# A change to a kernel

A Trainium2 kernel in raw Bass. Each change is traced through the code before it is run; then its result is given, and at the end why.

## The inputs

From the reference program:

~~~python
kernel_name = 'mk_gnn_preln_d2_gnn_r64_96c50f'
~~~

The reference program's inputs, by name, type and shape:

~~~text
x: float32 [50000, 128]
src: int32 [12500]
dst: int32 [12500]
edge_attr_128: float32 [12500, 128]
edge_weight1: float32 [12500, 1]
L0_gnn_W_in: float32 [128, 128]
L0_gnn_b_in: float32 [128]
L0_gnn_Wq: float32 [2, 128, 128]
L0_gnn_bq: float32 [2, 128]
L0_gnn_Wk: float32 [2, 128, 128]
L0_gnn_bk: float32 [2, 128]
L0_gnn_Wv: float32 [2, 128, 128]
L0_gnn_bv: float32 [2, 128]
L0_gnn_We: float32 [2, 1, 128]
L0_gnn_Wskip: float32 [2, 128, 128]
L0_gnn_bskip: float32 [2, 128]
L0_gnn_Wbeta: float32 [2, 384, 1]
L0_gnn_bn_gamma: float32 [2, 128]
L0_gnn_bn_beta: float32 [2, 128]
L1_gnn_u: float32 [64, 128]
L1_gnn_W1a: float32 [256, 256]
L1_gnn_b1a: float32 [256]
L1_gnn_W1b: float32 [256, 128]
L1_gnn_b1b: float32 [128]
L1_gnn_W2a: float32 [384, 256]
L1_gnn_b2a: float32 [256]
L1_gnn_W2b: float32 [256, 128]
L1_gnn_b2b: float32 [128]
~~~

## The kernel

This version passes the check below. Parts that the changes do not touch are left out, as marked.

~~~python
from collections import namedtuple
from contextlib import ExitStack, contextmanager
import concourse.bass as bass
from concourse import mybir
ALU = mybir.AluOpType
ACT = mybir.ActivationFunctionType
F32 = mybir.dt.float32
I32 = mybir.dt.int32
NODES, EDGES, D, HEADS, LAYERS = 50000, 12500, 128, 4, 2
HD = D // HEADS
TILE, TILES = 125, 4
CH = TILE * TILES
NCHUNK, ECHUNK = NODES // CH, EDGES // CH
# ... lines 14 to 16 left out
MAPW = 16
NOWHERE = 1 << 20
AHEAD = 16
def Group(**named):
    return namedtuple("Group", named)(**named)
def made(k):
    return k + AHEAD + 1
def pipeline(eng, n, unroll, stages, peel=0):
# ... lines 25 to 27 left out
        for lag, stage in stages:
# ... lines 29 to 40 left out
def phase(nc, name):
    sems, begin = [], []
    def sem(n, at=0):
        sems.append(nc.alloc_semaphore(f"{name}_{n}"))
# ... lines 45 to 47 left out
    def start(eng):
        for s, at in begin:
            eng.sem_inc(s, at)
# ... lines 51 to 62 left out
def hold(sp, seen, sem, value):
    sp.wait_ge(sem, value)
    sp.sem_inc(seen, 1)
def rows_of(table, row0):
    return table[bass.ds(row0, CH), :].rearrange("(p j) f -> p (j f)", j=TILES)
def cols_of(table, col0, n=CH):
    return table[:, bass.ds(col0, n)]
# ... lines 70 to 75 left out
def move_rows(eng, out, in_, sem, n=16):
    eng.dma_start(out[0:SPLIT], in_[0:SPLIT]).then_inc(sem, n)
    eng.dma_start(out[SPLIT:TILE], in_[SPLIT:TILE]).then_inc(sem, n)
def flat(buf, q):
    return buf[:, q].rearrange("p j f -> p (j f)")
def tile_cols(t, j, ordered):
    return t[:, j:CH:TILES] if ordered else t[:, j * TILE:(j + 1) * TILE]
def by_tile(ps):
    return ps[:, 0:CH].rearrange("f (j p) -> f j p", j=TILES)
def in_order(t, ordered):
    return t.rearrange("f (p j) -> f j p", j=TILES) if ordered else t.rearrange("f (j p) -> f j p", j=TILES)
def prepare(nc, a, w, scratch):
    with phase(nc, "prep") as ph, nc.Block() as block:
        loaded, ones_made, pool_made = ph.count("loaded"), ph.count("ones_made"), ph.count("pool_made")
# ... lines 90 to 106 left out
        ps = ph.ps("small")
# ... lines 108 to 111 left out
            def load(dst, src):
                sp.dma_start(dst, src).then_inc(loaded, 16)
                n_loads.append(1)
# ... lines 115 to 174 left out
        def _(dve):
# ... lines 176 to 201 left out
            dve.sem_inc(dve_made, 99 - n)
        @block.tensor
        def _(pe):
            pe.wait_ge(loaded, all_loaded)
# ... lines 206 to 208 left out
            last.then_inc(pe_made, 1)
# ... lines 210 to 213 left out
            for h in range(2):
                last = pe.matmul(psg[:, 300 + h:301 + h], w2u[:, h * 128:(h + 1) * 128], ucol[:], start=True, stop=True)
            last.then_inc(pe_made, 1)
def norm_stats(dve, x, st, stats_made):
    for j in range(x.shape[1]):
        last = dve.bn_stats(st[:, j], x[:, j])
    last.then_inc(stats_made, 1)
def norm_aggr(dve, st, mv, stats_seen, aggr_made):
    dve.sem_inc(stats_seen, 1)
    for j in range(st.shape[1]):
        last = dve.bn_aggr(mv[:, j], st[:, j])
    last.then_inc(aggr_made, 1)
def norm_bias(dve, nb, mv, rstd, sem):
    dve.scalar_tensor_tensor(out=nb, in0=mv[:, :, 0], scalar=-1.0, in1=rstd, op0=ALU.mult, op1=ALU.mult).then_inc(sem, 1)
def norm_relu(act, xn, x, rstd, nb, sem):
    for j in range(x.shape[1]):
        last = act.activation(xn[:, j], x[:, j], ACT.Relu, bias=nb[:, j:j + 1], scale=rstd[:, j:j + 1])
    last.then_inc(sem, 1)
def to_T(pe, ps, rows, ident, sem):
    for j in range(TILES):
        last = pe.transpose(ps[:, j * TILE:(j + 1) * TILE], rows[:, j], ident[0:TILE, 0:TILE])
    last.then_inc(sem, 1)
def to_rows(pe, ps, t, ident, ordered, sem):
# ... lines 237 to 339 stand in the diff
                    pe.wait_ge(m.xn, made(k))
                    pe.wait_ge(m.h0, made(k - 2))
                    to_T(pe, psT[q % 2], xn[:, q % 2], w.ident, m.xT)
                def first(k, q, r):
                    pe.wait_ge(m.h0, made(k))
# ... lines 345 to 370 stand in the diff
        agg = ph.sb("agg", [128, 3, 2])
        sq = ph.sb("sq", [128, 3])
        tmp = ph.sb("tmp", [128, 8])
        rs = ph.sb("rs", [128, 4])
        ratio = EDGES / NODES
        @block.vector
        def _(dve):
            n = 0
# ... lines 379 to 383 left out
            after(dve.bn_aggr(agg[:, 0], w.ystats[:]))
            after(dve.bn_aggr(agg[:, 1], w.wends[:]))
            after(dve.bn_aggr(agg[:, 2], w.ends[:]))
            after(dve.tensor_tensor(sq[:], agg[:, :, 0], agg[:, :, 0], ALU.mult))
            after(dve.tensor_tensor(sq[:], sq[:], agg[:, :, 1], ALU.add))
            after(dve.tensor_tensor(tmp[:, 0:1], agg[:, 1, 0:1], agg[:, 2, 0:1], ALU.subtract))
            after(dve.scalar_tensor_tensor(out=tmp[:, 1:2], in0=tmp[:, 0:1], scalar=ratio, in1=agg[:, 0, 0:1], op0=ALU.mult, op1=ALU.add))
# ... lines 391 to 396 left out
            after(dve.tensor_tensor(w.bn[:, 0:1], w.gamma[:, l:l + 1], rs[:, 1:2], ALU.mult))
            after(dve.tensor_tensor(tmp[:, 6:7], tmp[:, 1:2], w.bn[:, 0:1], ALU.mult))
            after(dve.tensor_tensor(w.bn[:, 1:2], w.beta[:, l:l + 1], tmp[:, 6:7], ALU.subtract))
        @block.gpsimd
        def _(pool):
            pool.wait_ge(done, 12)
            pool.tensor_tensor(rs[:, 1:2], rs[:, 0:1], w.power[:, 0:1], ALU.pow).then_inc(pool_done, 1)
def dense_second(nc, a, w, scratch):
    U = 8
    with phase(nc, "second") as ph:
        yin = ph.sb("yin", [128, U, CH])
        hin = ph.sb("hin", [128, U, CH])
        act1 = ph.sb("act1", [128, 2, CH])
        h2 = ph.sb("h2", [128, U, CH])
        rows = ph.sb("rows", [TILE, U, TILES, D])
        sig = ph.sb("sig", [128, 2, CH])
        y = ph.sb("y", [128, U, CH])
        psR = [ph.ps(f"psR{s}") for s in range(2)]
        psX = [ph.ps(f"psX{s}") for s in range(2)]
# ... lines 416 to 426 stand in the diff
                    hold(sp, ph.seen, m.h2, made(2 * t + 1 - U))
                    sp.dma_start(pair_cols(hin, q), cols_of(scratch.hT, t * 2 * CH, 2 * CH)).then_inc(h_loaded[q], 16)
                def store_rows(t, q, r):
                    hold(sp, ph.seen, m.rows, made(2 * t + 1))
                    dst = pair_rows(scratch.h2, t * 2 * CH)
                    sp.dma_start(dst[0:SPLIT], pair(rows, q)[0:SPLIT]).then_inc(rows_stored[q], 16)
                    sp.dma_start(dst[SPLIT:TILE], pair(rows, q)[SPLIT:TILE]).then_inc(rows_stored2[q], 16)
                def store_y(t, q, r):
# ... lines 435 to 440 stand in the diff
            @block.scalar
            def _(act):
                def bn(k, q, r):
                    act.wait_ge(y_loaded[q // 2], 16 * r + 16)
                    act.wait_ge(m.h2, made(k - 2))
                    act.activation(act1[:, q % 2], yin[:, q], ACT.Relu, bias=w.bn[:, 1:2], scale=w.bn[:, 0:1]).then_inc(m.bn, 1)
                def make_rows(k, q, r):
                    act.wait_ge(m.turned, made(k))
                    act.wait_ge(rows_stored[q // 2], 16 * r + 16)
                    act.wait_ge(rows_stored2[q // 2], 16 * r + 16)
                    act.copy(flat(rows, q), psR[q % 2][0:TILE]).then_inc(m.rows, 1)
                def make_sig(k, q, r):
                    act.wait_ge(m.xz, made(k))
# ... lines 454 to 461 stand in the diff
                    dve.wait_ge(m.xz, made(k - U))
                    dve.tensor_tensor(h2[:, q], act1[:, q % 2], hin[:, q], ALU.add).then_inc(m.h2, 1)
                def make_y(k, q, r):
                    dve.wait_ge(m.sig, made(k))
                    dve.wait_ge(m.ystats, made(k - U))
                    dve.wait_ge(y_stored[q // 2], 16 * r + 16)
                    dve.scalar_tensor_tensor(out=y[:, q], in0=psX[q % 2][:, 0:CH], scalar=w.bskip[:, 1:2],
                                             in1=sig[:, q % 2], op0=ALU.add, op1=ALU.mult).then_inc(m.y, 1)
# ... lines 470 to 476 stand in the diff
                    pe.wait_ge(m.rows, made(k - 2))
                    to_rows(pe, psR[q % 2], h2[:, q], w.ident, False, m.turned)
                def skip(k, q, r):
                    pe.wait_ge(m.h2, made(k))
                    pe.wait_ge(m.y, made(k - 2))
                    pe.matmul(psZ[q % 2][:, 0:CH], w.gate_h[:, 1], h2[:, q], start=True, stop=True)
                    pe.matmul(psX[q % 2][:, 0:CH], w.Wskip[:, 1], h2[:, q], start=True, stop=True).then_inc(m.xz, 1)
                pipeline(pe, NCHUNK, U, [(2, skip), (2, turn)])
def dense_last(nc, a, w, scratch, out):
    U = 8
    with phase(nc, "last") as ph:
# ... lines 488 to 493 left out
        xn = ph.sb("xn", [TILE, 2, TILES, D])
        st = ph.sb("st", [TILE, 4, TILES, 6])
        mv = ph.sb("mv", [TILE, 4, TILES, 2])
        ve = ph.sb("ve", [TILE, 4, TILES])
        rstd = ph.sb("rstd", [TILE, 4, TILES])
        nb = ph.sb("nb", [TILE, 4, TILES])
# ... lines 500 to 502 left out
        psR, psT = ([ph.ps(f"{n}{s}") for s in range(2)] for n in ("psR", "psT"))
        psH = [ph.ps(f"psH{h}") for h in range(2)]
        psO = [ph.ps(f"psO{s}") for s in range(2)]
        y_loaded, x_loaded = ph.loaded("y_loaded", 4), ph.loaded("x_loaded", 4)
# ... lines 507 to 510 left out
        with nc.Block() as block:
            @block.sync
            def _(sp):
                ph.start(sp)
                def load(t, q, r):
                    hold(sp, ph.seen, m.bn, made(2 * t + 1 - U))
                    sp.dma_start(pair_cols(yin, q), cols_of(scratch.yT, t * 2 * CH, 2 * CH)).then_inc(y_loaded[q], 16)
                    hold(sp, ph.seen, m.xh, made(2 * t + 1 - U))
                    move_rows(sp, pair(hin, q), pair_rows(scratch.h2, t * 2 * CH), x_loaded[q])
                    move_rows(sp, pair(xin, q), pair_rows(a["x"], t * 2 * CH), x_loaded[q])
# ... lines 521 to 540 left out
                def make_xn(k, q, r):
                    act.wait_ge(m.nb, made(k))
                    act.wait_ge(m.xT, made(k - 2))
                    norm_relu(act, xn[:, q % 2], x1[:, q], rstd[:, q % 4], nb[:, q % 4], m.xn)
# ... lines 545 to 579 left out
                def stats(k, q, r):
                    dve.wait_ge(m.x1, made(k))
                    dve.wait_ge(m.aggr, made(k - 4))
                    norm_stats(dve, x1[:, q], st[:, q % 4], m.stats)
                def aggr(k, q, r):
                    dve.wait_ge(m.stats, made(k))
                    dve.wait_ge(m.xn, made(k - 4))
                    norm_aggr(dve, st[:, q % 4], mv[:, q % 4], m.seen, m.aggr)
                def bias(k, q, r):
                    dve.wait_ge(m.rstd, made(k))
                    dve.wait_ge(m.xn, made(k - 4))
                    norm_bias(dve, nb[:, q % 4], mv[:, q % 4], rstd[:, q % 4], m.nb)
# ... lines 592 to 603 left out
            def _(pe):
                def turn(k, q, r):
                    pe.wait_ge(m.bn, made(k))
                    pe.wait_ge(m.x1, made(k - 2))
                    to_rows(pe, psR[q % 2], act1[:, q % 2], w.ident, False, m.turned)
                def turn_back(k, q, r):
                    pe.wait_ge(m.xn, made(k))
                    pe.wait_ge(m.g, made(k - 2))
                    to_T(pe, psT[q % 2], xn[:, q % 2], w.ident, m.xT)
                def hidden(k, q, r):
# ... lines 614 to 616 left out
                    for h in range(2):
                        last = pe.matmul(psH[h][:, 0:CH], w.W2a[:, 0, h * 128:(h + 1) * 128], g[:, q % 2], start=True, stop=True)
                    last.then_inc(m.hidden, 1)
                def output(k, q, r):
# ... lines 621 to 623 left out
                    for j in range(TILES):
                        for h in range(2):
                            last = pe.matmul(psO[q % 2][0:TILE, j * D:(j + 1) * D], tile_cols(hid[:, q % 4, h], j, False), w.W2b[:, h],
                                             start=(h == 0), stop=(h == 1))
                    last.then_inc(m.o_ps, 1)
                pipeline(pe, NCHUNK, U, [(1, turn), (8, hidden), (6, turn_back), (10, output)])
def by_edge(t):
    return t.rearrange("f (p j) -> f j p", j=TILES)
def edge_window(scratch, col0):
    return scratch.dst_pad[0:1, bass.ds(col0, CH + 2)].to_broadcast([128, CH + 2])
def index_slot(table, e0):
    return table[bass.ds(e0, CH)].rearrange("(p j) -> p j", j=TILES)
def gather(pool, seen, rows, table, index, sem):
    pool.sem_inc(seen, 1)
    for j in range(TILES):
        pool.indirect_dma_start(rows[:, j], None, table, bass.IndirectOffsetOnAxis(index[:, j:j + 1], 0),
                                bounds_check=table.shape[0] - 1, oob_is_err=False).then_inc(sem, 16)
def scatter_ends(pool, seen, table, rows, index, sem):
    pool.sem_inc(seen, 1)
# ... lines 643 to 793 stand in the diff
    with phase(nc, f"att{l}") as ph:
        hd, hs = ph.sb("hd", [128, U, CH]), ph.sb("hs", [128, U, CH])
        ew = ph.sb("ew", [1, U, CH])
        win = ph.sb("win", [128, U, CH + 2], I32)
        qs, prod = ph.sb("qs", [128, 2, CH]), ph.sb("prod", [128, 2, CH])
        cont, apart = ph.sb("cont", [128, U, CH + 1]), ph.sb("apart", [128, 2, CH])
        mx = ph.sb("mx", [128, 2, CH + 1])
# ... lines 801 to 805 left out
        psQ, psK, psA, psX, psZ = (ph.ps(n) for n in ("psQ", "psK", "psA", "psX", "psZ"))
        psV = [ph.ps(f"psV{s}") for s in range(2)]
        in_loaded = ph.loaded("in_loaded", U)
        idx = ph.sb("idx", [TILE, U, TILES], I32)
        idx_loaded, moved = ph.loaded("idx_loaded", U), ph.loaded("moved", U)
        if l == 0:
            er = ph.sb("er", [TILE, U, TILES, MAPW], I32)
        else:
            rows = ph.sb("rows", [TILE, U, TILES, D])
            psT = ph.ps("psT")
# ... lines 816 to 819 left out
        with nc.Block() as block:
            @block.sync
            def _(sp):
                ph.start(sp)
                def load_index(k, q, r):
                    hold(sp, ph.seen, m.xT if l else m.scattered, made(k - U))
                    sp.dma_start(idx[:, q], index_slot(scratch.src_row if l else scratch.end_index, k * CH)).then_inc(idx_loaded[q], 16)
                    if l == 0:
                        sp.dma_start(er[:, q].rearrange("p j w -> p (j w)"), scratch.edge_row[bass.ds(k * CH, CH), :].rearrange(
                            "(p j) w -> p (j w)", j=TILES)).then_inc(idx_loaded[q], 16)
                def load(k, q, r):
                    hold(sp, ph.seen, m.gated, made(k - U))
                    sp.dma_start(hd[:, q], cols_of(scratch.hdT, k * CH)).then_inc(in_loaded[q], 16)
# ... lines 833 to 846 left out
                def turn(k, q, r):
                    pe.wait_ge(moved[q], 16 * TILES * (r + 1))
                    pe.wait_ge(m.hs, made(k - 1))
                    to_T(pe, psT, rows[:, q], w.ident, m.xT)
# ... lines 851 to 867 left out
                def skip(k, q, r):
                    pe.wait_ge(m.dx, made(k - 1))
                    pe.wait_ge(m.th, made(k - 1))
                    pe.matmul(psX[:, 0:CH], w.Wskip[:, l], hd[:, q], start=True, stop=True)
                    pe.matmul(psZ[:, 0:CH], w.gate_h[:, l], hd[:, q], start=True, stop=False).then_inc(m.xz, 1)
# ... lines 873 to 878 left out
                def fetch(k, q, r):
                    pool.wait_ge(idx_loaded[q], 16 * r + 16)
                    pool.wait_ge(m.xT, made(k - U))
                    gather(pool, ph.seen, rows[:, q], scratch.h2, idx[:, q], moved[q])
# ... lines 883 to 997 left out
    U = 6
    with phase(nc, f"upd{l}") as ph:
        yn, hd, yw = (ph.sb(n, [128, U, CH]) for n in ("yn", "hd", "yw"))
        xd = ph.sb("xd", [TILE, U, TILES, D])
        win = ph.sb("win", [128, U, CH + 2], I32)
        cont = ph.sb("cont", [128, U, CH])
        yb, act1, actw, sig, yw2, ywn = (ph.sb(n, [128, 2, CH]) for n in ("yb", "act1", "actw", "sig", "yw2", "ywn"))
        hn, hw = ph.sb("hn", [128, U, CH]), ph.sb("hw", [128, U, CH])
        rows = ph.sb("rows", [TILE, U, TILES, D])
        psR = [ph.ps(f"psR{s}") for s in range(2)]
        psX = [ph.ps(f"psX{s}") for s in range(2)]
        psZ = [ph.ps(f"psZ{s}") for s in range(2)]
# ... lines 1010 to 1013 left out
        table = scratch.h2 if l == 0 else scratch.x1
# ... lines 1015 to 1102 left out
def edge_last(nc, a, w, scratch, out):
    U = 4
    N2 = 2 * TILES
    with phase(nc, "elast") as ph:
        si, ends = (ph.sb(n, [TILE, U, TILES], I32) for n in ("si", "ends"))
# ... lines 1108 to 1110 left out
        xn = ph.sb("xn", [TILE, 2, N2, D])
        st = ph.sb("st", [TILE, U, N2, 6])
        mv = ph.sb("mv", [TILE, U, N2, 2])
        ve = ph.sb("ve", [TILE, U, N2])
        rstd, nb = ph.sb("rstd", [TILE, U, N2]), ph.sb("nb", [TILE, U, N2])
        g = ph.sb("g", [128, U, 2, CH])
        eT = ph.sb("eT", [128, 2, CH])
        win = ph.sb("win", [128, U, CH + 2], I32)
        cont, cnt = ph.sb("cont", [128, 2, CH]), ph.sb("cnt", [128, 2, CH])
# ... lines 1120 to 1125 left out
        psT = [ph.ps(f"psT{s}") for s in range(2)]
# ... lines 1127 to 1129 left out
        idx_loaded, ends_loaded, x_loaded, ea_loaded, run_loaded = (
            ph.loaded(n, U) for n in ("idx_loaded", "ends_loaded", "x_loaded", "ea_loaded", "run_loaded"))
        moved, placed = ph.loaded("moved", U), ph.loaded("placed", U)
# ... lines 1133 to 1135 left out
        per = 16 * TILES
        with nc.Block() as block:
# ... lines 1138 to 1159 left out
                def fetch(k, q, r):
                    pool.wait_ge(idx_loaded[q], 16 * r + 16)
                    pool.wait_ge(m.xn, made(k - U))
                    gather(pool, ph.seen, x[:, q, TILES:N2], scratch.x1, si[:, q], moved[q])
# ... lines 1164 to 1187 left out
                def stats(k, q, r):
                    dve.wait_ge(moved[q], per * r + per)
                    dve.wait_ge(x_loaded[q], 16 * r + 16)
                    dve.wait_ge(m.aggr, made(k - U))
                    norm_stats(dve, x[:, q], st[:, q], m.stats)
                def aggr(k, q, r):
                    dve.wait_ge(m.stats, made(k))
                    dve.wait_ge(m.xn, made(k - U))
                    norm_aggr(dve, st[:, q], mv[:, q], m.aggr_seen, m.aggr)
                def bias(k, q, r):
                    dve.wait_ge(m.rstd, made(k))
                    dve.wait_ge(m.xn, made(k - U))
                    norm_bias(dve, nb[:, q], mv[:, q], rstd[:, q], m.nb)
# ... lines 1201 to 1282 left out
            def _(act):
                def make_xn(k, q, r):
                    act.wait_ge(m.nb, made(k))
                    act.wait_ge(m.xT, made(k - 2))
                    norm_relu(act, xn[:, q % 2], x[:, q], rstd[:, q], nb[:, q], m.xn)
# ... lines 1288 to 1292 left out
                def make_msg(k, q, r):
                    act.wait_ge(m.psm, made(k))
                    act.wait_ge(m.tot, made(k - 2))
                    act.activation(msg[:, q % 2], psM[:, 0:CH], ACT.Identity, bias=w.b1b[:, 0:1]).then_inc(m.msg, 1)
                def make_eT(k, q, r):
                    act.wait_ge(m.eaT, made(k))
                    act.wait_ge(m.hidden, made(k - 2))
                    act.activation(by_edge(eT[:, q % 2]), by_tile(psT[0]), ACT.Identity).then_inc(m.eT, 1)
                def half(k, q, r):
                    act.wait_ge(m.hidden, made(k))
                    act.wait_ge(m.psm, made(k - 2))
                    act.activation(hid[:, q % 2, 0], psH[0][:, 0:CH], ACT.Relu, bias=w.b1a[:, 0:1]).then_inc(m.hid0, 1)
                def half2(k, q, r):
                    act.wait_ge(m.hidden2, made(k))
                    act.wait_ge(m.o_ps, made(k - 2))
                    act.activation(hid2[:, q % 2, 0], psG[0][:, 0:CH], ACT.Relu, bias=w.b2u[:, 0:1]).then_inc(m.hid20, 1)
                pipeline(act, ECHUNK, U, [(3, make_g), (2, make_xn), (4, make_msg), (3, make_eT), (5, half2), (3, half)])
def program(nc, a, out):
    dram = lambda n, s, d=F32: nc.dram_tensor(n, s, d, kind="Internal").ap()
    scratch = Group(
        dst_pad=dram("dst_pad", (1, EDGES + 2), I32), end_index=dram("end_index", (EDGES,), I32),
        node_map=dram("node_map", (NODES, MAPW), I32), edge_row=dram("edge_row", (EDGES, MAPW), I32),
        src_row=dram("src_row", (EDGES,), I32),
        hT=dram("hT", (128, NODES)), yT=dram("yT", (128, NODES)),
        h2=dram("h2_rows", (NODES + EDGES, D)), x1=dram("x1_rows", (NODES + EDGES, D)),
        xd=dram("xd_rows", (EDGES, D)), x1d=dram("x1d_rows", (EDGES, D)),
        hdT=dram("hdT", (128, EDGES)), hsT=dram("hsT", (128, EDGES)), ydT=dram("ydT", (128, EDGES)),
        ywT=dram("ywT", (128, EDGES)))
    with ExitStack() as ctx:
        sb = lambda n, s, d=F32: ctx.enter_context(nc.sbuf_tensor(n, s, d))
        L = LAYERS
        w = Group(
            W_in=sb("W_in", [128, D]), Wq=sb("Wq", [128, L, D]), Wk=sb("Wk", [128, L, D]), Wv=sb("Wv", [128, L, D]),
            Wskip=sb("Wskip", [128, L, D]), We=sb("We", [1, L, D]), gate_h=sb("gate_h", [128, L, D]),
            gate_out=sb("gate_out", [128, L, D]), heads=sb("heads", [128, D]), ident=sb("ident", [128, 128]),
            W1a=sb("W1a", [128, 2, 256]), W1b=sb("W1b", [128, 2, D]), W2a=sb("W2a", [128, 2, 256]),
            W2b=sb("W2b", [128, 2, D]), b_in=sb("b_in", [128, 1]), bq=sb("bq", [128, L]), bk=sb("bk", [128, L]),
            bv=sb("bv", [128, L]), bskip=sb("bskip", [128, L]), gamma=sb("gamma", [128, L]), beta=sb("beta", [128, L]),
            gate_b=sb("gate_b", [128, L]), gate_bh=sb("gate_bh", [128, L]), b1a=sb("b1a", [128, 2]),
            b1b=sb("b1b", [128, 1]), b2u=sb("b2u", [128, 2]), b2b=sb("b2b", [TILE, D]),
            power=sb("power", [128, 2 * TILES]), eps=sb("eps", [128, 2 * TILES]), two=sb("two", [128, 1]),
# ... lines 1334 to 1342 stand in the diff
        attention(nc, a, w, scratch, 1)
        batch_norm_params(nc, w, 1)
        edge_update(nc, a, w, scratch, 1)
        dense_last(nc, a, w, scratch, out)
        edge_last(nc, a, w, scratch, out)
_INS = ['x', 'src', 'dst', 'edge_attr_128', 'edge_weight1', 'L0_gnn_W_in', 'L0_gnn_b_in', 'L0_gnn_Wq', 'L0_gnn_bq',
        'L0_gnn_Wk', 'L0_gnn_bk', 'L0_gnn_Wv', 'L0_gnn_bv', 'L0_gnn_We', 'L0_gnn_Wskip', 'L0_gnn_bskip',
        'L0_gnn_Wbeta', 'L0_gnn_bn_gamma', 'L0_gnn_bn_beta', 'L1_gnn_u', 'L1_gnn_W1a', 'L1_gnn_b1a', 'L1_gnn_W1b',
# ... lines 1351 to 1365 left out
~~~

## The check

Each version is built for the chip and then run in the instruction-level simulator with its race detector on. The run must end, and the outputs must be finite and agree with the reference within bounds. A version can fail by a data race, a semaphore race, a deadlock, NaN or inf, wrong values, a read of memory that it has not written, or a refusal by the build. The simulator fills memory that was never written with NaN and refuses most reads of bytes that still belong to an earlier tile.

## Change 1, to the kernel above

~~~diff
--- before.py
+++ after.py
@@ -237,103 +237,138 @@
     for j in range(TILES):
         last = pe.transpose(ps[0:TILE, j * D:(j + 1) * D], tile_cols(t, j, ordered), ident[:])
     last.then_inc(sem, 1)
-def dense_first(nc, a, w, scratch):
-    U = 4
+def first_layer_in(nc, a, w, scratch):
+    U, DST, SRC = 6, 4, 5
+    chunks = NCHUNK + 2 * ECHUNK
     with phase(nc, "first") as ph:
+        index = ph.sb("index", [TILE, 2, TILES], I32)
         x = ph.sb("x", [TILE, U, TILES, D])
         xn = ph.sb("xn", [TILE, 2, TILES, D])
         st = ph.sb("st", [TILE, 2, TILES, 6])
-        mv = ph.sb("mv", [TILE, 2, TILES, 2])
-        ve = ph.sb("ve", [TILE, 2, TILES])
-        rstd = ph.sb("rstd", [TILE, 2, TILES])
-        nb = ph.sb("nb", [TILE, 2, TILES])
-        h0 = ph.sb("h0", [128, 2, CH])
-        h1 = ph.sb("h1", [128, U, CH])
-        sig = ph.sb("sig", [128, 2, CH])
-        y = ph.sb("y", [128, U, CH])
-        psT = [ph.ps(f"psT{s}") for s in range(2)]
-        psW = [ph.ps(f"psW{s}") for s in range(2)]
-        psX = [ph.ps(f"psX{s}") for s in range(2)]
-        psZ = [ph.ps(f"psZ{s}") for s in range(2)]
+        mv = ph.sb("mv", [TILE, U, TILES, 2])
+        ve, rstd, nb = (ph.sb(n, [TILE, U, TILES]) for n in ("ve", "rstd", "nb"))
+        h0, sig = ph.sb("h0", [128, 2, CH]), ph.sb("sig", [128, 2, CH])
+        h1, y = ph.sb("h1", [128, U, CH]), ph.sb("y", [128, U, CH])
+        win = ph.sb("win", [128, CH + 2], I32)
+        cont, ywn = ph.sb("cont", [128, CH]), ph.sb("ywn", [128, CH])
+        psT, psW, psX, psZ = ([ph.ps(f"{n}{s}") for s in range(2)] for n in ("psT", "psW", "psX", "psZ"))
         x_loaded = ph.loaded("x_loaded", U)
+        index_loaded, win_loaded = ph.loaded("index_loaded", 2), ph.count("win_loaded")
+        xd_stored = ph.stored("xd_stored", 1)[0]
         h1_stored, y_stored = ph.stored("h1_stored", U), ph.stored("y_stored", U)
-        src, src_row = ph.sb("src", [TILE, NCHUNK], I32), ph.sb("src_row", [TILE, NCHUNK], I32)
-        si, entry = ph.sb("si", [TILE, U, 1], I32), ph.sb("entry", [TILE, U, MAPW], I32)
-        src_loaded, src_stored, looked_up = ph.count("src_loaded"), ph.count("src_stored"), ph.loaded("looked_up", U)
-        names = "si row stats seen aggr eps rstd nb xn xT h0 w_in h1 xz sig y ystats".split()
-        m = Group(**{n: ph.stage(n + "_made") for n in names})
+        names = "stats seen aggr eps rstd nb xn xT h0 w_in h1 xz sig y ystats cont ywn"
+        m = Group(**{n: ph.stage(n + "_made") for n in names.split()})
+        x_full = lambda q: 32 if q < DST else 16 * TILES
+        def chunk(q, r):
+            return (4 * r + q) * CH if q < DST else r * CH
+        def kept(q, r, back=0):
+            q -= back
+            if q < 0:
+                q, r = q + U, r - 1
+            return made(5 * r + min(q, DST))
         with nc.Block() as block:
             @block.sync
             def _(sp):
                 ph.start(sp)
-                sp.dma_start(src[:], a["src"].rearrange("(p t) -> p t", t=NCHUNK)).then_inc(src_loaded, 16)
                 def load(k, q, r):
-                    hold(sp, ph.seen, m.xn, made(k - U))
-                    move_rows(sp, flat(x, q), rows_of(a["x"], k * CH), x_loaded[q])
+                    if q < DST:
+                        hold(sp, ph.seen, m.xn, made(k - U))
+                        move_rows(sp, flat(x, q), rows_of(a["x"], chunk(q, r)), x_loaded[q])
+                    if q == 1:
+                        hold(sp, ph.seen, m.stats, made(k - U + DST - 1))
+                        sp.dma_start(index[:, 0], index_slot(a["dst"], r * CH)).then_inc(index_loaded[0], 16)
+                    if q == 3:
+                        hold(sp, ph.seen, m.stats, made(k - U + SRC - 3))
+                        sp.dma_start(index[:, 1], index_slot(a["src"], r * CH)).then_inc(index_loaded[1], 16)
+                def store_x(k, q, r):
+                    if q == DST:
+                        hold(sp, ph.seen, x_loaded[q], x_full(q) * (r + 1))
+                        move_rows(sp, rows_of(scratch.xd, r * CH), flat(x, q), xd_stored)
+                def load_window(k, q, r):
+                    if q == DST:
+                        hold(sp, ph.seen, m.ywn, made(r - 1))
+                        sp.dma_start(win[:], edge_window(scratch, r * CH)).then_inc(win_loaded, 16)
                 def store_h(k, q, r):
+                    table = scratch.hT if q < DST else scratch.hdT if q == DST else scratch.hsT
                     hold(sp, ph.seen, m.h1, made(k))
-                    sp.dma_start(cols_of(scratch.hT, k * CH), h1[:, q]).then_inc(h1_stored[q], 16)
+                    sp.dma_start(cols_of(table, chunk(q, r)), h1[:, q]).then_inc(h1_stored[q], 16)
                 def store_y(k, q, r):
-                    hold(sp, ph.seen, m.y, made(k))
-                    sp.dma_start(cols_of(scratch.yT, k * CH), y[:, q]).then_inc(y_stored[q], 16)
-                pipeline(sp, NCHUNK, U, [(0, load), (7, store_h), (9, store_y)])
-                sp.wait_ge(m.row, made(NCHUNK - 1))
-                sp.dma_start(scratch.src_row.rearrange("(p t) -> p t", t=NCHUNK), src_row[:]).then_inc(src_stored, 16)
-                sp.wait_ge(src_stored, 16)
+                    if q != SRC:
+                        hold(sp, ph.seen, m.y, kept(q, r))
+                        sp.dma_start(cols_of(scratch.yT if q < DST else scratch.ywT, chunk(q, r)), y[:, q]).then_inc(y_stored[q], 16)
+                pipeline(sp, chunks, U, [(0, load), (2, store_x), (8, load_window), (10, store_h), (14, store_y)])
+                sp.wait_ge(xd_stored, 16 + 32 * ECHUNK)
                 for q in range(U):
-                    sp.wait_ge(h1_stored[q], 16 + 16 * (NCHUNK // U))
-                    sp.wait_ge(y_stored[q], 16 + 16 * (NCHUNK // U))
+                    sp.wait_ge(h1_stored[q], 16 + 16 * (chunks // U))
+                    if q != SRC:
+                        sp.wait_ge(y_stored[q], 16 + 16 * (chunks // U))
+            @block.gpsimd
+            def _(pool):
+                def fetch(k, q, r):
+                    if q < 2:
+                        return
+                    end, half = (q - 2) // 2, q % 2
+                    to = DST + end
+                    pool.wait_ge(index_loaded[end], 16 * r + 16)
+                    pool.wait_ge(m.xn, made(k - q + to - U))
+                    if end == 0:
+                        pool.wait_ge(xd_stored, 32 * r + 16)
+                    pool.sem_inc(ph.seen, 1)
+                    for j in (2 * half, 2 * half + 1):
+                        pool.indirect_dma_start(x[:, to, j], None, a["x"], bass.IndirectOffsetOnAxis(index[:, end, j:j + 1], 0),
+                                                bounds_check=NODES - 1, oob_is_err=False).then_inc(x_loaded[to], 16)
+                def make_rstd(k, q, r):
+                    pool.wait_ge(m.aggr, made(k))
+                    pool.wait_ge(m.xn, made(k - U))
+                    pool.tensor_tensor(ve[:, q], mv[:, q, :, 1], w.eps[0:TILE, 0:TILES], ALU.add).then_inc(m.eps, 1)
+                    pool.wait_ge(m.eps, made(k))
+                    pool.tensor_tensor(rstd[:, q], ve[:, q], w.power[0:TILE, 0:TILES], ALU.pow).then_inc(m.rstd, 1)
+                pipeline(pool, chunks, U, [(3, make_rstd), (0, fetch)])
             @block.vector
             def _(dve):
-                def take_index(k, q, r):
-                    dve.wait_ge(m.row, made(k - U))
-                    dve.tensor_copy(si[:, q], src[:, bass.ds(k, 1)]).then_inc(m.si, 1)
-                def take_row(k, q, r):
-                    dve.wait_ge(looked_up[q], 16 * r + 16)
-                    dve.tensor_copy(src_row[:, bass.ds(k, 1)], entry[:, q, 0:1]).then_inc(m.row, 1)
                 def stats(k, q, r):
-                    dve.wait_ge(x_loaded[q], 32 * r + 32)
+                    dve.wait_ge(x_loaded[q], x_full(q) * (r + 1))
                     dve.wait_ge(m.aggr, made(k - 2))
                     norm_stats(dve, x[:, q], st[:, q % 2], m.stats)
                 def aggr(k, q, r):
                     dve.wait_ge(m.stats, made(k))
-                    dve.wait_ge(m.xn, made(k - 2))
-                    norm_aggr(dve, st[:, q % 2], mv[:, q % 2], m.seen, m.aggr)
+                    dve.wait_ge(m.xn, made(k - U))
+                    norm_aggr(dve, st[:, q % 2], mv[:, q], m.seen, m.aggr)
                 def bias(k, q, r):
                     dve.wait_ge(m.rstd, made(k))
-                    dve.wait_ge(m.xn, made(k - 2))
-                    norm_bias(dve, nb[:, q % 2], mv[:, q % 2], rstd[:, q % 2], m.nb)
+                    dve.wait_ge(m.xn, made(k - U))
+                    norm_bias(dve, nb[:, q], mv[:, q], rstd[:, q], m.nb)
                 def make_h1(k, q, r):
                     dve.wait_ge(m.w_in, made(k))
-                    dve.wait_ge(m.xz, made(k - U))
+                    if q != SRC:
+                        dve.wait_ge(m.xz, kept(q, r, U))
                     dve.wait_ge(h1_stored[q], 16 * r + 16)
                     dve.tensor_scalar(h1[:, q], psW[q % 2][:, 0:CH], w.b_in[:, 0:1], 0.0, ALU.add, ALU.max).then_inc(m.h1, 1)
                 def make_y(k, q, r):
-                    dve.wait_ge(m.sig, made(k))
-                    dve.wait_ge(m.ystats, made(k - U))
+                    if q == SRC:
+                        return
+                    dve.wait_ge(m.sig, kept(q, r))
+                    dve.wait_ge(m.ystats, kept(q, r, U))
                     dve.wait_ge(y_stored[q], 16 * r + 16)
                     dve.scalar_tensor_tensor(out=y[:, q], in0=psX[q % 2][:, 0:CH], scalar=w.bskip[:, 0:1],
                                              in1=sig[:, q % 2], op0=ALU.add, op1=ALU.mult).then_inc(m.y, 1)
                 def ystats(k, q, r):
-                    dve.wait_ge(m.y, made(k))
-                    dve.bn_stats(w.ystats[:, bass.ds(k * 6, 6)], y[:, q]).then_inc(m.ystats, 1)
-                dve.wait_ge(src_loaded, 16)
-                pipeline(dve, NCHUNK, U, [(0, take_index), (3, take_row), (1, bias), (0, stats), (4, make_h1), (0, aggr), (6, make_y), (7, ystats)])
-            @block.gpsimd
-            def _(pool):
-                def make_rstd(k, q, r):
-                    pool.wait_ge(m.aggr, made(k))
-                    pool.wait_ge(m.xn, made(k - 2))
-                    pool.tensor_tensor(ve[:, q % 2], mv[:, q % 2, :, 1], w.eps[0:TILE, 0:TILES], ALU.add).then_inc(m.eps, 1)
-                    pool.wait_ge(m.eps, made(k))
-                    pool.tensor_tensor(rstd[:, q % 2], ve[:, q % 2], w.power[0:TILE, 0:TILES], ALU.pow).then_inc(m.rstd, 1)
-                def look_up(k, q, r):
-                    pool.wait_ge(m.si, made(k))
-                    pool.wait_ge(m.row, made(k - U))
-                    pool.sem_inc(ph.seen, 1)
-                    pool.indirect_dma_start(entry[:, q], None, scratch.node_map, bass.IndirectOffsetOnAxis(si[:, q], 0),
-                                            bounds_check=NODES - 1, oob_is_err=False).then_inc(looked_up[q], 16)
-                pipeline(pool, NCHUNK, U, [(0, make_rstd), (0, look_up)])
+                    if q == SRC:
+                        return
+                    if q < DST:
+                        dve.wait_ge(m.y, kept(q, r))
+                        dve.bn_stats(w.ystats[:, bass.ds((4 * r + q) * 6, 6)], y[:, q]).then_inc(m.ystats, 1)
+                        return
+                    dve.wait_ge(win_loaded, 16 * r + 16)
+                    dve.wait_ge(m.ywn, made(r - 1))
+                    dve.tensor_tensor(cont[:], win[:, 2:CH + 2], win[:, 1:CH + 1], ALU.is_equal).then_inc(m.cont, 1)
+                    dve.wait_ge(m.cont, made(r))
+                    dve.wait_ge(m.y, kept(q, r))
+                    dve.wait_ge(m.ystats, kept(q, r, 1))
+                    dve.scalar_tensor_tensor(out=ywn[:], in0=cont[:], scalar=-1.0, in1=y[:, q], op0=ALU.add, op1=ALU.mult).then_inc(m.ywn, 1)
+                    dve.wait_ge(m.ywn, made(r))
+                    dve.bn_stats(w.wends[:, bass.ds(r * 6, 6)], ywn[:]).then_inc(m.ystats, 1)
+                pipeline(dve, chunks, U, [(4, bias), (9, make_h1), (2, stats), (12, make_y), (2, aggr), (13, ystats)])
             @block.tensor
             def _(pe):
                 def turn(k, q, r):
@@ -345,26 +380,33 @@
                     pe.wait_ge(m.h1, made(k - 2))
                     pe.matmul(psW[q % 2][:, 0:CH], w.W_in[:], h0[:, q % 2], start=True, stop=True).then_inc(m.w_in, 1)
                 def skip(k, q, r):
+                    if q == SRC:
+                        return
                     pe.wait_ge(m.h1, made(k))
-                    pe.wait_ge(m.y, made(k - 2))
+                    pe.wait_ge(m.y, kept(q, r, 2))
                     pe.matmul(psZ[q % 2][:, 0:CH], w.gate_h[:, 0], h1[:, q], start=True, stop=True)
                     pe.matmul(psX[q % 2][:, 0:CH], w.Wskip[:, 0], h1[:, q], start=True, stop=True).then_inc(m.xz, 1)
-                pipeline(pe, NCHUNK, U, [(0, turn), (1, first), (3, skip)])
+                pipeline(pe, chunks, U, [(6, turn), (8, first), (10, skip)])
             @block.scalar
             def _(act):
                 def make_xn(k, q, r):
                     act.wait_ge(m.nb, made(k))
                     act.wait_ge(m.xT, made(k - 2))
-                    norm_relu(act, xn[:, q % 2], x[:, q], rstd[:, q % 2], nb[:, q % 2], m.xn)
+                    norm_relu(act, xn[:, q % 2], x[:, q], rstd[:, q], nb[:, q], m.xn)
                 def make_h0(k, q, r):
                     act.wait_ge(m.xT, made(k))
                     act.wait_ge(m.w_in, made(k - 2))
-                    act.activation(h0[:, q % 2], psT[q % 2][:, 0:CH], ACT.Identity).then_inc(m.h0, 1)
+                    if q < DST:
+                        act.activation(h0[:, q % 2], psT[q % 2][:, 0:CH], ACT.Identity).then_inc(m.h0, 1)
+                    else:
+                        act.activation(by_edge(h0[:, q % 2]), by_tile(psT[q % 2]), ACT.Identity).then_inc(m.h0, 1)
                 def make_sig(k, q, r):
-                    act.wait_ge(m.xz, made(k))
-                    act.wait_ge(m.y, made(k - 2))
+                    if q == SRC:
+                        return
+                    act.wait_ge(m.xz, kept(q, r))
+                    act.wait_ge(m.y, kept(q, r, 2))
                     act.activation(sig[:, q % 2], psZ[q % 2][:, 0:CH], ACT.Sigmoid, bias=w.gate_b[:, 0:1]).then_inc(m.sig, 1)
-                pipeline(act, NCHUNK, U, [(0, make_xn), (1, make_h0), (4, make_sig)])
+                pipeline(act, chunks, U, [(7, make_h0), (5, make_xn), (11, make_sig)])
 def batch_norm_params(nc, w, l):
     with phase(nc, f"bn{l}") as ph, nc.Block() as block:
         done, pool_done = ph.count("dve_done"), ph.count("pool_done")
@@ -416,11 +458,15 @@
         psZ = [ph.ps(f"psZ{s}") for s in range(2)]
         y_loaded, h_loaded = ph.loaded("y_loaded", U // 2), ph.loaded("h_loaded", U // 2)
         rows_stored, rows_stored2, y_stored = (ph.stored(n, U // 2) for n in ("rows_stored", "rows_stored2", "y_stored"))
-        m = Group(**{n: ph.stage(n + "_made") for n in "bn h2 turned rows xz sig y ystats".split()})
+        src, src_row = ph.sb("src", [TILE, NCHUNK], I32), ph.sb("src_row", [TILE, NCHUNK], I32)
+        si, entry = ph.sb("si", [TILE, U, 1], I32), ph.sb("entry", [TILE, U, MAPW], I32)
+        src_loaded, src_stored, looked_up = ph.count("src_loaded"), ph.count("src_stored"), ph.loaded("looked_up", U)
+        m = Group(**{n: ph.stage(n + "_made") for n in "si row bn h2 turned rows xz sig y ystats".split()})
         with nc.Block() as block:
             @block.sync
             def _(sp):
                 ph.start(sp)
+                sp.dma_start(src[:], a["src"].rearrange("(p t) -> p t", t=NCHUNK)).then_inc(src_loaded, 16)
                 def load(t, q, r):
                     hold(sp, ph.seen, m.bn, made(2 * t + 1 - U))
                     sp.dma_start(pair_cols(yin, q), cols_of(scratch.yT, t * 2 * CH, 2 * CH)).then_inc(y_loaded[q], 16)
@@ -435,6 +481,9 @@
                     hold(sp, ph.seen, m.y, made(2 * t + 1))
                     sp.dma_start(cols_of(scratch.yT, t * 2 * CH, 2 * CH), pair_cols(y, q)).then_inc(y_stored[q], 16)
                 pipeline(sp, NCHUNK // 2, U // 2, [(0, load), (5, store_rows), (6, store_y)])
+                sp.wait_ge(m.row, made(NCHUNK - 1))
+                sp.dma_start(scratch.src_row.rearrange("(p t) -> p t", t=NCHUNK), src_row[:]).then_inc(src_stored, 16)
+                sp.wait_ge(src_stored, 16)
                 for sems in (rows_stored, rows_stored2, y_stored):
                     for q in range(U // 2):
                         sp.wait_ge(sems[q], 16 + 16 * len(range(q, NCHUNK // 2, U // 2)))
@@ -454,8 +503,23 @@
                     act.wait_ge(m.y, made(k - 2))
                     act.activation(sig[:, q % 2], psZ[q % 2][:, 0:CH], ACT.Sigmoid, bias=w.gate_b[:, 1:2]).then_inc(m.sig, 1)
                 pipeline(act, NCHUNK, U, [(3, make_sig), (0, bn), (3, make_rows)])
+            @block.gpsimd
+            def _(pool):
+                def look_up(k, q, r):
+                    pool.wait_ge(m.si, made(k))
+                    pool.wait_ge(m.row, made(k - U))
+                    pool.sem_inc(ph.seen, 1)
+                    pool.indirect_dma_start(entry[:, q], None, scratch.node_map, bass.IndirectOffsetOnAxis(si[:, q], 0),
+                                            bounds_check=NODES - 1, oob_is_err=False).then_inc(looked_up[q], 16)
+                pipeline(pool, NCHUNK, U, [(0, look_up)])
             @block.vector
             def _(dve):
+                def take_index(k, q, r):
+                    dve.wait_ge(m.row, made(k - U))
+                    dve.tensor_copy(si[:, q], src[:, bass.ds(k, 1)]).then_inc(m.si, 1)
+                def take_row(k, q, r):
+                    dve.wait_ge(looked_up[q], 16 * r + 16)
+                    dve.tensor_copy(src_row[:, bass.ds(k, 1)], entry[:, q, 0:1]).then_inc(m.row, 1)
                 def make_h2(k, q, r):
                     dve.wait_ge(m.bn, made(k))
                     dve.wait_ge(h_loaded[q // 2], 16 * r + 16)
@@ -470,7 +534,8 @@
                 def ystats(k, q, r):
                     dve.wait_ge(m.y, made(k))
                     dve.bn_stats(w.ystats[:, bass.ds(k * 6, 6)], y[:, q]).then_inc(m.ystats, 1)
-                pipeline(dve, NCHUNK, U, [(1, make_h2), (4, make_y), (5, ystats)])
+                dve.wait_ge(src_loaded, 16)
+                pipeline(dve, NCHUNK, U, [(0, take_index), (3, take_row), (1, make_h2), (4, make_y), (5, ystats)])
             @block.tensor
             def _(pe):
                 def turn(k, q, r):
@@ -643,151 +708,6 @@
     for j in range(TILES):
         pool.indirect_dma_start(table, bass.IndirectOffsetOnAxis(index[:, j:j + 1], 0), rows[:, j], None,
                                 bounds_check=table.shape[0] - 1, oob_is_err=False).then_inc(sem, 16)
-def edge_first(nc, a, w, scratch):
-    U = 4
-    N2 = 2 * TILES
-    with phase(nc, "efirst") as ph:
-        di, si = (ph.sb(n, [TILE, U, TILES], I32) for n in ("di", "si"))
-        x = ph.sb("x", [TILE, U, N2, D])
-        xn = ph.sb("xn", [TILE, 2, N2, D])
-        st = ph.sb("st", [TILE, U, N2, 6])
-        mv = ph.sb("mv", [TILE, U, N2, 2])
-        ve = ph.sb("ve", [TILE, U, N2])
-        rstd = ph.sb("rstd", [TILE, U, N2])
-        nb = ph.sb("nb", [TILE, U, N2])
-        h0 = ph.sb("h0", [128, 2, 2, CH])
-        h1 = ph.sb("h1", [128, U, 2, CH])
-        win = ph.sb("win", [128, U, CH + 2], I32)
-        cont = ph.sb("cont", [128, 2, CH])
-        sig = ph.sb("sig", [128, 2, CH])
-        yw = ph.sb("yw", [128, U, CH])
-        ywn = ph.sb("ywn", [128, CH])
-        psT = [ph.ps(f"psT{s}") for s in range(2)]
-        psW = [ph.ps(f"psW{s}") for s in range(2)]
-        psX, psZ = ([ph.ps(f"{n}{s}") for s in range(2)] for n in ("psX", "psZ"))
-        idx_loaded, win_loaded = ph.loaded("idx_loaded", U), ph.loaded("win_loaded", U)
-        moved = ph.loaded("moved", U)
-        xd_stored, hd_stored, hs_stored, yw_stored = (ph.stored(n, U) for n in ("xd_stored", "hd_stored", "hs_stored", "yw_stored"))
-        names = "stats aggr_seen aggr eps rstd nb xn xT h0 w_in h1d h1s xz sig yw cont ywn ywstats"
-        m = Group(**{n: ph.stage(n + "_made") for n in names.split()})
-        per = 16 * 2 * TILES
-        with nc.Block() as block:
-            @block.sync
-            def _(sp):
-                ph.start(sp)
-                def load(k, q, r):
-                    hold(sp, ph.seen, m.stats, made(k - U))
-                    sp.dma_start(di[:, q], index_slot(a["dst"], k * CH)).then_inc(idx_loaded[q], 16)
-                    sp.dma_start(si[:, q], index_slot(a["src"], k * CH)).then_inc(idx_loaded[q], 16)
-                def load_window(k, q, r):
-                    hold(sp, ph.seen, m.cont, made(k - U))
-                    sp.dma_start(win[:, q], edge_window(scratch, k * CH)).then_inc(win_loaded[q], 16)
-                def store_x(k, q, r):
-                    hold(sp, ph.seen, moved[q], per * r + per)
-                    move_rows(sp, rows_of(scratch.xd, k * CH), x[:, q, 0:TILES].rearrange("p j f -> p (j f)"), xd_stored[q])
-                def store_h(k, q, r):
-                    hold(sp, ph.seen, m.h1d, made(k))
-                    sp.dma_start(cols_of(scratch.hdT, k * CH), h1[:, q, 0]).then_inc(hd_stored[q], 16)
-                    hold(sp, ph.seen, m.h1s, made(k))
-                    sp.dma_start(cols_of(scratch.hsT, k * CH), h1[:, q, 1]).then_inc(hs_stored[q], 16)
-                def store_y(k, q, r):
-                    hold(sp, ph.seen, m.yw, made(k))
-                    sp.dma_start(cols_of(scratch.ywT, k * CH), yw[:, q]).then_inc(yw_stored[q], 16)
-                pipeline(sp, ECHUNK, U, [(0, load), (4, load_window), (3, store_x), (7, store_h), (9, store_y)])
-                for q in range(U):
-                    n = len(range(q, ECHUNK, U))
-                    sp.wait_ge(moved[q], per * n)
-                    sp.wait_ge(xd_stored[q], 16 + 32 * n)
-                    for sems in (hd_stored, hs_stored, yw_stored):
-                        sp.wait_ge(sems[q], 16 + 16 * n)
-            @block.gpsimd
-            def _(pool):
-                def fetch(k, q, r):
-                    pool.wait_ge(idx_loaded[q], 32 * r + 32)
-                    pool.wait_ge(m.xn, made(k - U))
-                    pool.wait_ge(xd_stored[q], 32 * r + 16)
-                    gather(pool, ph.seen, x[:, q, 0:TILES], a["x"], di[:, q], moved[q])
-                    gather(pool, ph.seen, x[:, q, TILES:N2], a["x"], si[:, q], moved[q])
-                def make_rstd(k, q, r):
-                    pool.wait_ge(m.aggr, made(k))
-                    pool.wait_ge(m.xn, made(k - U))
-                    pool.tensor_tensor(ve[:, q], mv[:, q, :, 1], w.eps[0:TILE, 0:N2], ALU.add).then_inc(m.eps, 1)
-                    pool.wait_ge(m.eps, made(k))
-                    pool.tensor_tensor(rstd[:, q], ve[:, q], w.power[0:TILE, 0:N2], ALU.pow).then_inc(m.rstd, 1)
-                pipeline(pool, ECHUNK, U, [(2, make_rstd), (0, fetch)])
-            @block.vector
-            def _(dve):
-                def stats(k, q, r):
-                    dve.wait_ge(moved[q], per * r + per)
-                    dve.wait_ge(m.aggr, made(k - U))
-                    norm_stats(dve, x[:, q], st[:, q], m.stats)
-                def aggr(k, q, r):
-                    dve.wait_ge(m.stats, made(k))
-                    dve.wait_ge(m.xn, made(k - U))
-                    norm_aggr(dve, st[:, q], mv[:, q], m.aggr_seen, m.aggr)
-                def bias(k, q, r):
-                    dve.wait_ge(m.rstd, made(k))
-                    dve.wait_ge(m.xn, made(k - U))
-                    norm_bias(dve, nb[:, q], mv[:, q], rstd[:, q], m.nb)
-                def make_h1(k, q, r):
-                    dve.wait_ge(m.w_in, made(k))
-                    dve.wait_ge(m.xz, made(k - U))
-                    dve.wait_ge(hd_stored[q], 16 * r + 16)
-                    dve.wait_ge(hs_stored[q], 16 * r + 16)
-                    dve.tensor_scalar(h1[:, q, 0], psW[0][:, 0:CH], w.b_in[:, 0:1], 0.0, ALU.add, ALU.max).then_inc(m.h1d, 1)
-                    dve.tensor_scalar(h1[:, q, 1], psW[1][:, 0:CH], w.b_in[:, 0:1], 0.0, ALU.add, ALU.max).then_inc(m.h1s, 1)
-                def make_cont(k, q, r):
-                    dve.wait_ge(win_loaded[q], 16 * r + 16)
-                    dve.wait_ge(m.ywn, made(k - 2))
-                    dve.tensor_tensor(cont[:, q % 2], win[:, q, 2:CH + 2], win[:, q, 1:CH + 1], ALU.is_equal).then_inc(m.cont, 1)
-                def make_yw(k, q, r):
-                    dve.wait_ge(m.sig, made(k))
-                    dve.wait_ge(yw_stored[q], 16 * r + 16)
-                    dve.scalar_tensor_tensor(out=yw[:, q], in0=psX[q % 2][:, 0:CH], scalar=w.bskip[:, 0:1],
-                                             in1=sig[:, q % 2], op0=ALU.add, op1=ALU.mult).then_inc(m.yw, 1)
-                    dve.wait_ge(m.yw, made(k))
-                    dve.wait_ge(m.cont, made(k))
-                    dve.wait_ge(m.ywstats, made(k - 1))
-                    dve.scalar_tensor_tensor(out=ywn[:], in0=cont[:, q % 2], scalar=-1.0, in1=yw[:, q], op0=ALU.add, op1=ALU.mult).then_inc(m.ywn, 1)
-                    dve.wait_ge(m.ywn, made(k))
-                    dve.bn_stats(w.wends[:, bass.ds(k * 6, 6)], ywn[:]).then_inc(m.ywstats, 1)
-                pipeline(dve, ECHUNK, U, [(2, bias), (5, make_h1), (0, stats), (0, aggr), (7, make_cont), (7, make_yw)])
-            @block.tensor
-            def _(pe):
-                def turn(k, q, r):
-                    pe.wait_ge(m.xn, made(k))
-                    pe.wait_ge(m.h0, made(k - 1))
-                    for j in range(N2):
-                        last = pe.transpose(psT[j // TILES][:, (j % TILES) * TILE:(j % TILES + 1) * TILE], xn[:, q % 2, j], w.ident[0:TILE, 0:TILE])
-                    last.then_inc(m.xT, 1)
-                def first(k, q, r):
-                    pe.wait_ge(m.h0, made(k))
-                    pe.wait_ge(m.h1s, made(k - 1))
-                    for s in range(2):
-                        last = pe.matmul(psW[s][:, 0:CH], w.W_in[:], h0[:, q % 2, s], start=True, stop=True)
-                    last.then_inc(m.w_in, 1)
-                def skip(k, q, r):
-                    pe.wait_ge(m.h1d, made(k))
-                    pe.wait_ge(m.yw, made(k - 2))
-                    pe.matmul(psZ[q % 2][:, 0:CH], w.gate_h[:, 0], h1[:, q, 0], start=True, stop=True)
-                    pe.matmul(psX[q % 2][:, 0:CH], w.Wskip[:, 0], h1[:, q, 0], start=True, stop=True).then_inc(m.xz, 1)
-                pipeline(pe, ECHUNK, U, [(4, first), (3, turn), (6, skip)])
-            @block.scalar
-            def _(act):
-                def make_xn(k, q, r):
-                    act.wait_ge(m.nb, made(k))
-                    act.wait_ge(m.xT, made(k - 2))
-                    norm_relu(act, xn[:, q % 2], x[:, q], rstd[:, q], nb[:, q], m.xn)
-                def make_h0(k, q, r):
-                    act.wait_ge(m.xT, made(k))
-                    act.wait_ge(m.w_in, made(k - 2))
-                    act.activation(by_edge(h0[:, q % 2, 0]), by_tile(psT[0]), ACT.Identity)
-                    act.activation(by_edge(h0[:, q % 2, 1]), by_tile(psT[1]), ACT.Identity).then_inc(m.h0, 1)
-                def make_sig(k, q, r):
-                    act.wait_ge(m.xz, made(k))
-                    act.wait_ge(m.yw, made(k - 2))
-                    act.activation(sig[:, q % 2], psZ[q % 2][:, 0:CH], ACT.Sigmoid, bias=w.gate_b[:, 0:1]).then_inc(m.sig, 1)
-                pipeline(act, ECHUNK, U, [(3, make_h0), (2, make_xn), (6, make_sig)])
 def attention(nc, a, w, scratch, l):
     U = 6
     D0 = 2 * l
@@ -1334,9 +1254,8 @@
             ystats=sb("ystats", [128, 6 * NCHUNK]), ends=sb("ends", [128, 6 * ECHUNK]), wends=sb("wends", [128, 6 * ECHUNK]),
             bn=sb("bn", [128, 2]))
         prepare(nc, a, w, scratch)
-        edge_first(nc, a, w, scratch)
+        first_layer_in(nc, a, w, scratch)
         attention(nc, a, w, scratch, 0)
-        dense_first(nc, a, w, scratch)
         batch_norm_params(nc, w, 0)
         edge_update(nc, a, w, scratch, 0)
         dense_second(nc, a, w, scratch)
~~~

### Trace

**Step 1. Hunks in order.**
- `dense_first` becomes `first_layer_in`: U=6, slots 0–3 nodes, 4 `DST`, 5 `SRC`; chunks = 100 + 2·25 = 150. New `index`, single `win`/`cont`/`ywn`; semaphores `index_loaded`, `win_loaded`, `xd_stored`, `kept` counts. PSUM stays at eight tiles, psT/psW/psX/psZ twice.
- PE and ACT stages get new lags; ACT gets a `by_edge` branch.
- `dense_second` takes in the src lookup: `src`, `src_row`, `si`, `entry`, `look_up`, `take_index`, `take_row`.
- `edge_first` is removed.
- `program` drops `dense_first` after attention 0 and calls `first_layer_in` before it.

**Step 2. Chunk maps.** 150/6 = 25 rounds exactly. `(4 * r + q) * CH` gives node chunks 0..3 at r=0, 48..51 at r=12, 96..99 at r=24. Edge chunk r runs 0..24. The ystats slice `(4 * r + q) * 6` ends at 600 = 6·100, the wends slice at 150 = 6·25. All columns are covered once.

**Step 3. `kept` counts.** Stages that skip SRC increment five times a round: q=0..3 yield index 5r+q, DST yields 5r+4. `kept(q,r)` gives that index. With back=2 and q=0 it becomes q=4, r-1, index 5r-1, the DST of the round before, the last user of bank 0. With q=1 it becomes q=5, r-1, clipped to 5r-1, later than slot 3's use of bank 1 and thus enough. With q=2 it is 5r, slot 0. Back=U gives the same slot one round before. Lowest value is `made(-5)` = 12, harmless given the AHEAD start. Parity holds since U is even.

**Step 4. Does the split gather fill DST and SRC correctly?** `end, half = (q - 2) // 2, q % 2`: q=2 → (0,0), 3 → (0,1), 4 → (1,0), 5 → (1,1). Each issues two DMAs of 16, so 64 per slot per round, and `x_full` is 16·4 = 64. Nodes: two DMAs of 16 = 32. Every wait is for the full total, which is what the Trainium skill requires of a DMA semaphore.

**Step 5. Reuse of x and index.** `made(k - q + to - U)` is 6r+to-6, the same slot one round back. xn there follows nb, rstd, aggr, stats, so all readers but the store are covered. The store of DST is covered by `pool.wait_ge(xd_stored, 32 * r + 16)`: start 16, plus 32 per round; at r=1 it asks 48, the full first store. For `index[:, 0]` at q=1, `made(k - U + DST - 1)` = 6(r-1)+4; stats of DST waited for 64, so both gather halves had consumed the indices. At q=3, 6r+3-6+2 = 6(r-1)+5, likewise for SRC. No two rounds' increments on `x_loaded[4]` are in flight together, because the next gather lies behind xn. SP's own wait on it in `store_x` lies ahead of the `xd_stored` increments that gate the next gather.

**Step 6. The window chain.** `load_window` waits ywn r-1; that instruction waited for cont r-1, the reader of win. cont is rewritten after `m.ywn, made(r - 1)`. ywn is rewritten after `kept(q, r, 1)` = 5r+3, beyond the bn_stats at 5r-1 that read it. y[DST] is rewritten after ystats 5(r-1)+4 and after its store. The skill says DVE read-after-write needs a semaphore even on one engine; `m.cont`, `m.y` and the second `m.ywn` wait supply these.

**Step 7. Other buffers.** st has two slots: stats waits aggr k-2. mv, ve, rstd, nb now have U slots, with waits on xn k-U. h1[q] waits `h1_stored` and, except SRC, xz one round back; SRC's h1 is never read by skip, so the missing wait costs nothing. psT: turn waits h0 k-2. psW: first waits h1 k-2. psX and psZ: skip waits y, and y follows sig, so both readers are finished. No bank is touched by two engines at once.

**Step 8. Can the engines wait in a ring?** Take tick T. Pool runs rstd(T-3), then fetch(T); the closest fetch is q=2, needing xn(T-4), which ACT runs at tick T+1. That needs bias(T-4), first in DVE's tick T, needing rstd(T-4), issued by Pool at T-1. It needs xT(T-6) on PE at tick T, needing xn(T-6) and h0(T-8), both in ACT tick T-1. ACT's preceding h0(T-6) needs w_in(T-8) in PE tick T, needing h1(T-10) in DVE tick T-1. DVE's earlier stats reach T-3, the SRC slot fetched at Pool ticks T-4 and T-3. No back edge.

SP at T: load waits xn(T-6), ACT T-1; store_h(T-10) waits h1, DVE T-1; store_y(T-14) waits y, DVE T-2. load_window of chunk k at tick k+8 waits ystats of k-6, DVE k+7, whose stats(k+5) was loaded at tick k+5 and whose h1 needs a store at tick k+2. Window r itself is read at DVE k+13. Stats of DST fall at 6r+6, after gathers at 6r+3; of SRC at 6r+7 after 6r+5. First trips use the start credits. The ring question closes negative.

**Step 9. Layout.** `index_slot` places edge 4p+j at [p,j]; `by_edge(h0)` from `by_tile(psT)` restores edge order, so hdT, hsT and ywT match the window's order. Node chunks keep the tile order of the previous hT. `flat(x, q)` to `rows_of(scratch.xd, ...)` agrees with p,j.

**Step 10. Moved order.** ystats is written before attention 0 rather than after; the printed attention buffers do not include it, and in layer 1 dense_second also fills it before attention 1. edge_window reads `dst_pad`, as before straight after `prepare`. node_map is read by `look_up`, now in dense_second, still after attention 0, where the scatter loads lie. `src_row` is read under `if l` in attention 1, after dense_second's final `sp.wait_ge(src_stored, 16)`. Left-out lines of `edge_update` are unseen; its printed buffers show no index tile.

**Step 11. Lookup in dense_second.** U=8: si and entry are reused after row k-8; looked_up reaches 16r+16. The four leftover chunks of 100 get slots 0..3 at r=12. DVE take_index(T) precedes take_row(T-3); Pool only depends on those, so no cycle with h2 or y. The src view is 125·100 = 12500. Added SBUF is about 1.4 KiB on about 88 KB, ample.

**Step 12. End waits.** `xd_stored` 16+800; each h1_stored 16+400; y_stored omitted only for SRC, never stored. The removed block's waits on hd, hs and yw stores correspond to slots 4 and 5 here.

**Step 13. Weighing.** No fault was met. The riskiest new access is Pool overwriting x[DST] while SP stores it to xd; `pool.wait_ge(xd_stored, 32 * r + 16)` closes it. The hidden `pipeline` body and left-out update lines carry the remaining doubt. The forecast is a pass.

Verdict before the run: it passes the check (chance of passing: 86 in 100).

### Result

The version passed the check.

## Why change 1 passed

A near version failed with a semaphore race:

~~~text
SemaphoreRace: PE (I-1770) increments semaphore 134:first_xz_made from 21 to 22 and is not ordered after Activation (I-2022)'s wait for it >= 20, which can be met by PE (I-1742) (incremented it to 20) and also by this update: on hardware the wait may pass after either.
~~~

From that version to this one (the hunks that bear on the fault; 3 others are left out):

~~~diff
--- before.py
+++ after.py
@@ -262,4 +262,9 @@
         def chunk(q, r):
             return (4 * r + q) * CH if q < DST else r * CH
+        def kept(q, r, back=0):
+            q -= back
+            if q < 0:
+                q, r = q + U, r - 1
+            return made(5 * r + min(q, DST))
         with nc.Block() as block:
             @block.sync
@@ -336,13 +341,13 @@
                 def make_h1(k, q, r):
                     dve.wait_ge(m.w_in, made(k))
-                    dve.wait_ge(m.xz, made(k - U))
+                    if q != SRC:
+                        dve.wait_ge(m.xz, kept(q, r, U))
                     dve.wait_ge(h1_stored[q], 16 * r + 16)
                     dve.tensor_scalar(h1[:, q], psW[q % 2][:, 0:CH], w.b_in[:, 0:1], 0.0, ALU.add, ALU.max).then_inc(m.h1, 1)
                 def make_y(k, q, r):
                     if q == SRC:
-                        dve.sem_inc(m.y, 1)
                         return
-                    dve.wait_ge(m.sig, made(k))
-                    dve.wait_ge(m.ystats, made(k - U))
+                    dve.wait_ge(m.sig, kept(q, r))
+                    dve.wait_ge(m.ystats, kept(q, r, U))
                     dve.wait_ge(y_stored[q], 16 * r + 16)
                     dve.scalar_tensor_tensor(out=y[:, q], in0=psX[q % 2][:, 0:CH], scalar=w.bskip[:, 0:1],
@@ -377,9 +381,8 @@
                     pe.matmul(psW[q % 2][:, 0:CH], w.W_in[:], h0[:, q % 2], start=True, stop=True).then_inc(m.w_in, 1)
                 def skip(k, q, r):
+                    if q == SRC:
+                        return
                     pe.wait_ge(m.h1, made(k))
-                    if q == SRC:
-                        pe.sem_inc(m.xz, 1)
-                        return
-                    pe.wait_ge(m.y, made(k - 2))
+                    pe.wait_ge(m.y, kept(q, r, 2))
                     pe.matmul(psZ[q % 2][:, 0:CH], w.gate_h[:, 0], h1[:, q], start=True, stop=True)
                     pe.matmul(psX[q % 2][:, 0:CH], w.Wskip[:, 0], h1[:, q], start=True, stop=True).then_inc(m.xz, 1)
@@ -399,9 +402,8 @@
                         act.activation(by_edge(h0[:, q % 2]), by_tile(psT[q % 2]), ACT.Identity).then_inc(m.h0, 1)
                 def make_sig(k, q, r):
-                    act.wait_ge(m.xz, made(k))
                     if q == SRC:
-                        act.sem_inc(m.sig, 1)
                         return
-                    act.wait_ge(m.y, made(k - 2))
+                    act.wait_ge(m.xz, kept(q, r))
+                    act.wait_ge(m.y, kept(q, r, 2))
                     act.activation(sig[:, q % 2], psZ[q % 2][:, 0:CH], ACT.Sigmoid, bias=w.gate_b[:, 0:1]).then_inc(m.sig, 1)
                 pipeline(act, chunks, U, [(7, make_h0), (5, make_xn), (11, make_sig)])
~~~

The place that could most easily have broken is the shared stage count when SRC does no skip work. The near version kept the counts aligned by a bare `pe.sem_inc(m.xz, 1)` in `skip`, placed before `pe.wait_ge(m.y, made(k - 2))`.

From the start credit of 16, chunk 3 raises `first_xz_made` to 20, chunk 4 to 21, chunk 5 (SRC) to 22. Chunk 5 waited only for its `h1`, and chunk 4 only for its `h1` and y(2). So nothing put the bare increment after Activation's wait for 20, or after the completion of chunk 3's matmul that raises the count to 20. PSUM's page says a sequencer increment can fire while an earlier matmul is in flight, so that wait could be met without chunk 3's result. The rule comes from the message: an increment that could also satisfy a wait must be ordered after that wait, or after the increments that the wait counts.

Now SRC returns with no increment, and `kept` counts five per round. The next increment to 22 is chunk 6's matmul behind `pe.wait_ge(m.y, kept(q, r, 2))`, index 4, value 21. That y follows `sig`, whose Activation wait for `xz` 21 comes after its wait for 20. `make_h1` and `make_sig` use the same numbering.

The trace in hindsight. The forecast was right. Step 3 decided it: its five-per-round recount holds, 5r-1 for slots 0 and 1 included. It checked which chunk a count names, not whether each increment is ordered after earlier waits or after the increments they count; step 5 asked that for `x_loaded` alone.

Step 11 is false in "about 1.4 KiB": 400 + 400 + 32 + 512 = 1,344 bytes, 1.31 KiB. Its "ample" also leaves out the persistent weights.

Step 8 assumed how the left-out `pipeline` body orders stages, and step 10 rested on left-out update and scatter lines. The pass settles those doubts in the simulator; nothing was run on a chip.

To carry over. When a stage is skipped for some slots, check that any bare increment kept to preserve the count is ordered, for every earlier wait that it could also meet, after that wait or after the increments that the wait counts, or renumber every wait and reuse distance to the increments that remain.
